# A change to a kernel

A Trainium2 kernel in raw Bass. Each change is traced through the code before it is run; then its result is given, and at the end why.

## The inputs

From the reference program:

~~~python
kernel_name = 'mk_xattn_seq_d1_seqx_r4_086c36'
~~~

The reference program's inputs, by name, type and shape:

~~~text
x: float32 [8, 256, 256]
ctx_1024: float32 [8, 77, 256]
L0_xattn_wq: float32 [256, 256]
L0_xattn_bq: float32 [256]
L0_xattn_wk: float32 [256, 256]
L0_xattn_bk: float32 [256]
L0_xattn_wv: float32 [256, 256]
L0_xattn_bv: float32 [256]
L0_xattn_wo: float32 [256, 256]
L0_xattn_bo: float32 [256]
L0_xattn_ln1_g: float32 [256]
L0_xattn_ln1_b: float32 [256]
L0_xattn_ln2_g: float32 [256]
L0_xattn_ln2_b: float32 [256]
L0_xattn_w1: float32 [256, 1024]
L0_xattn_b1: float32 [1024]
L0_xattn_w2: float32 [1024, 256]
L0_xattn_b2: float32 [256]
~~~

## The kernel

This version passes the check below. Parts that the changes do not touch are left out, as marked.

~~~python
import concourse.bass as bass
from concourse import mybir
from contextlib import ExitStack
def xattn_block_kernel(nc, x, ctx_in, wq, wk, wv, wo, w1, w2, columns, rows, out):
    f32, f16, i32 = mybir.dt.float32, mybir.dt.float16, mybir.dt.int32
    ALU, ACT, AX = mybir.AluOpType, mybir.ActivationFunctionType, mybir.AxisListType
    NBATCH, SQ, E = x.shape
    SK = ctx_in.shape[1]
    F = w1.shape[1]
    H = 16
    HD = E // H
    P = 128
    KT = E // P
    MT = F // P
    PAIRS = NBATCH // 2
    TOK = 2 * SQ
    TT = TOK // P
    NTOK = NBATCH * SQ
    CTOK = NBATCH * SK
    CSTART = [0, 128, 256, 384, CTOK - P]
    CTT = len(CSTART)
    CCH = CTOK // 2
    SK2 = 2 * SK
    NG = H // 2
    FILLS = [(0, 1, 2), (3, 4, 5), (6, 7)]
    NF = len(FILLS) * TT
    EPS = 1e-5
# ... lines 28 to 33 stand in the diff
        return 2 * ((pos % 2) * 4 + pos // 2) + slot % 2
    x_t = x.rearrange("b s e -> (b s) e").rearrange("(t p) e -> p t e", p=P)
    out_t = out.rearrange("b s e -> (b s) e").rearrange("(t p) e -> p t e", p=P)
    ctx_rows = ctx_in.rearrange("b s e -> (b s) e")
    stack = ExitStack()
    with stack:
        def sb(name, shape, dt):
            return stack.enter_context(nc.sbuf_tensor(name, shape, dt))
        def sem(name):
            return stack.enter_context(nc.semaphore(name))
        x_sb = sb("x_sb", [P, NTOK // P, E], f32)
# ... lines 45 to 51 left out
        c_sb = in_shared(f32, CTT * E, "p (t e) -> p t e", e=E)
        wraw = {n: in_shared(f32, KT * E, "p (c n) -> p c n", n=E) for n in ("q", "k", "v")}
# ... lines 54 to 56 left out
        wp = {n: sb(f"parts_{n}", [P, 2] + list(wraw[n].shape[1:]), f16) for n in wraw}
        cols = sb("cols", [P, 6 * KT + MT], f32)
        lng = {1: cols[:, 0:KT], 2: cols[:, 2 * KT:3 * KT]}
        lnb = {1: cols[:, KT:2 * KT], 2: cols[:, 3 * KT:4 * KT]}
        bcol = {"q": cols[:, 4 * KT:5 * KT], "k": cols[:, 5 * KT:6 * KT], "1": cols[:, 6 * KT:6 * KT + MT]}
        brows = sb("brows", [P, 3, E], f32)
        brow = {n: brows[:, j, :] for j, n in enumerate(("v", "o", "2"))}
        lnb1_rep = in_shared(f32, KT * P, "p (c n) -> p c n", n=P)
        bfull = {n: sb(f"bfull_{n}", [P, MT if n == "1" else KT], f32) for n in bcol}
        bscaled = {n: sb(f"bscaled_{n}", [P, KT], f32) for n in ("q", "k")}
        bv_full = sb("bv_full", [P, E], f32)
        bv_scaled = sb("bv_scaled", [P, E], f32)
# ... lines 69 to 73 left out
        scale_up = sb("scale_up", [P, 6], f32)
        scale_dn = sb("scale_dn", [P, 6], f32)
        sc_exp0 = sb("sc_exp0", [P, 1], f32)
        sc_exp = sb("sc_exp", [P, 1], f32)
        sc_vo = sb("sc_vo", [P, 1], f32)
        sc_12 = sb("sc_12", [P, 1], f32)
        COL = {"q": 0, "k": 1, "v": 2, "1": 3, "o": 4, "2": 5}
# ... lines 81 to 83 left out
        evenodd = sb("evenodd", [P, 2], f32)
        selector = sb("selector", [P, H], f16)
        zero = sb("zero", [P, 1], f32)
        c_hat = in_shared(f32, CTT * E, "p (t e) -> p t e", e=E)
        c_parts = in_shared(f16, CTT * E, "p (a t e) -> p a t e", a=2, e=E)
# ... lines 89 to 95 stand in the diff
        v_cur = sb("v_cur", [SK, 2, H, 32], f32)
        x_hat = sb("x_hat", [P, TT, E], f32)
        x_parts = sb("x_parts", [P, 2, TT, E], f16)
        xT = sb("xT", [P, 2, KT, TOK], f16)
        q_hi = sb("q_hi", [P, KT, TOK], f16)
        q_lo = sb("q_lo", [P, KT, TOK], f16)
        qpack = sb("qpack", [P, NG, TOK], f16)
# ... lines 103 to 120 left out
        def ln_buffers(n, w):
            small = {x: sb(f"ln{n}_{x}", [P, w], f32) for x in ("mean", "v", "h", "a", "b", "c", "y")}
            return dict(st=sb(f"ln{n}_st", [P, w, 6], f32), **small)
        ln_buf = {"rest": ln_buffers("rest", (PAIRS - 1) * TT), "2": ln_buffers("2", TT)}
        for n, w in (("c", CTT), ("1", TT)):
            ln_buf[n] = {x: t[:, 0:w] if x != "st" else t[:, 0:w, :] for x, t in ln_buf["rest"].items()}
# ... lines 127 to 134 stand in the diff
        ld_cols, ld_rows = sem("ld_cols"), sem("ld_rows")
        pool_const = sem("pool_const")
        consts_ready = sem("consts_ready")
        lnb_rep_ready = sem("lnb_rep_ready")
        ln_step = {n: sem(f"ln_step_{n}") for n in ("c", "1", "rest", "2")}
        hat_ready = {n: sem(f"hat_ready_{n}") for n in ("c", "1", "2")}
        hi_ready = {n: sem(f"hi_ready_{n}") for n in ("c", "1", "2", "o")}
        rest_ready = sem("rest_ready")
        centred = sem("centred")
        lo_ready = {n: sem(f"lo_ready_{n}") for n in ("c", "1", "2", "o")}
        cT_done, cT_hi, cT_lo = sem("cT_done"), sem("cT_hi"), sem("cT_lo")
        bias_mm = {"a": sem("bias_mm_a"), "b": sem("bias_mm_b")}
        gained = {"a": sem("gained_a_ready"), "b": sem("gained_b_ready")}
        amax_ready = {"a": sem("amax_ready_a"), "b": sem("amax_ready_b")}
        amax_shared = {"a": sem("amax_shared_a"), "b": sem("amax_shared_b")}
        scale_step = {"a": sem("scale_step_a"), "b": sem("scale_step_b")}
        scales_ready = {"a": sem("scales_ready_a"), "b": sem("scales_ready_b")}
# ... lines 152 to 159 stand in the diff
        q_done, qhi_ready, qlo_ready = sem("q_done"), sem("qhi_ready"), sem("qlo_ready")
        qpack_ready = sem("qpack_ready")
        s_done, smax_ready = sem("s_done"), sem("smax_ready")
        mhi_ready, m_ready, mT_done, mT_copied, m_rows = [sem(n) for n in (
            "mhi_ready", "m_ready", "mT_done", "mT_copied", "m_rows")]
        st_done, exp_done = sem("st_done"), sem("exp_done")
# ... lines 166 to 173 left out
        def wait(eng, s, value):
            if isinstance(value, int) and value <= 0:
                return
            eng.wait_ge(s, value)
        @block.sync
        def _(sp):
            for i, (lo, hi) in enumerate(((0, 4), (4, 5))):
                src = ctx_rows[0:4 * P, :].rearrange("(t p) e -> p t e", p=P) if i == 0 else \
                    ctx_rows[CTOK - P:CTOK, :].rearrange("(t p) e -> p t e", p=P)
                sp.dma_start(c_sb[:, lo:hi, :], src).then_inc(ld_c[i], 16)
# ... lines 184 to 205 stand in the diff
                    sp.wait_ge((qhi_ready, qlo_ready)[part], a * KT + KT)
                    for role in ((0, 2) if part == 0 else (1,)):
                        for j in range(4):
                            sp.dma_start(qpack[32 * role:32 * role + 32, 2 * j:2 * j + 2, :],
                                         src[32 * j:32 * j + 32, :, :]).then_inc(qpack_ready, 16)
            def store(f, t0, t1):
                for t in range(t0, t1):
                    sp.wait_ge(out_ready, f * TT + t + 1)
                    sp.dma_start(out_t[:, bass.ds(f * TT + t, 1), :], x1_res[:, t:t + 1, :]).then_inc(out_stored, 16)
# ... lines 215 to 224 left out
        def _(pool):
# ... lines 226 to 240 left out
            for first in (0, 16):
                const_step(pool.affine_select(out=selector[96:128, :], in_=selector[96:128, :],
                                              compare_op=ALU.not_equal, fill=SEL, base=-first,
                                              pattern=[[-1, H]], channel_multiplier=1))
# ... lines 245 to 260 stand in the diff
                    .then_inc(vcur_ready, 1)
                pool.wait_ge(ld_rows, 16)
                pool.wait_ge(vcur_ready, a + 1)
                wait(pool, x1_ready, a * TT)
                pool.tensor_tensor(x_res[:, :, :], x_sb[:, bass.ds(a * TT, TT), :],
                                   brow["o"][:, None, :].broadcast_to([P, TT, E]), ALU.add).then_inc(xres_ready, 1)
                pool.wait_ge(xres_ready, a + 1)
            def x1_with_bias(a):
                pool.wait_ge(x1_ready, a * TT + TT)
                wait(pool, out_stored, a * TT * 16)
                pool.tensor_tensor(x1_res[:, :, :], x1[:, :, :],
                                   brow["2"][:, None, :].broadcast_to([P, TT, E]), ALU.add).then_inc(x1res_ready, 1)
                pool.wait_ge(x1res_ready, a + 1)
            def normalise_x(a):
                pool.wait_ge(hi_ready["1"], a)
                pool.wait_ge(lo_ready["1"], a)
                pool.tensor_tensor(x_hat[:, :, :], x_sb[:, bass.ds(a * TT, TT), :],
                                   ln_buf["rest"]["mean"][:, bass.ds((a - 1) * TT, TT), None].broadcast_to([P, TT, E]),
                                   ALU.subtract).then_inc(centred, 1)
                pool.wait_ge(centred, a)
                pool.tensor_tensor(x_hat[:, :, :], x_hat[:, :, :],
                                   ln_buf["rest"]["y"][:, bass.ds((a - 1) * TT, TT), None].broadcast_to([P, TT, E]),
                                   ALU.mult).then_inc(hat_ready["1"], 1)
                pool.wait_ge(hat_ready["1"], a + 1)
                pool.wait_ge(xT_done, 2 * a)
                pool.tensor_tensor(x_parts[:, 0], x_hat[:, :, :], zero[:, :, None].broadcast_to([P, TT, E]), ALU.add)\
                    .then_inc(hi_ready["1"], 1)
                pool.wait_ge(hi_ready["1"], a + 1)
# ... lines 289 to 307 stand in the diff
        def _(act):
            def hi_part(n, a, src, dst):
                act.wait_ge(hat_ready[n], a + 1)
                act.activation(dst[:, 0], src[:, :, :], ACT.Copy).then_inc(hi_ready[n], 1)
            act.dma_start(cols[:, :], columns).then_inc(ld_cols, 16)
            act.dma_start(brows[:, :, :], rows.partition_broadcast(P)).then_inc(ld_rows, 16)
            act.wait_ge(pool_const, CONSTS)
# ... lines 315 to 342 stand in the diff
                    .then_inc(whi_ready[n], 1)
            def exps(a, s0, s1):
                for s in range(s0, s1):
                    act.wait_ge(st_done, a * NG + s + 1)
                    b0 = 2 * (s % 2)
                    act.activation(probs[:, 2 * s:2 * s + 2, :], bank[0:SK, b0:b0 + 2, :], ACT.Exp,
                                   scale=sc_exp[0:SK, :]).then_inc(exp_done, 1)
# ... lines 350 to 365 left out
            def gelus(f, m0, m1):
                for m in range(m0, m1):
                    act.wait_ge(f1_done, f * MT + m + 1)
                    if m >= 2:
                        act.wait_ge(glo_ready, f * MT + m - 1)
                    act.activation(g_full[:, m % 2, :], bank[:, 6 + m % 2, :], ACT.Gelu,
                                   bias=bfull["1"][:, m:m + 1], scale=scale_dn[:, 3:4]).then_inc(gelu_done, 1)
                    act.wait_ge(gelu_done, f * MT + m + 1)
                    act.activation(g_hi[:, m, :], g_full[:, m % 2, :], ACT.Copy, scale=scale_up[:, 3:4])\
                        .then_inc(ghi_ready, 1)
            def pair(a, mlp=True, nxt=True):
                if mlp:
# ... lines 378 to 383 stand in the diff
                if nxt:
                    queries_hi(a + 1, 1)
                exps(a, 3, 6)
                copy_o(a, 0)
                exps(a, 6, 8)
                for g in range(1, 4):
# ... lines 390 to 403 stand in the diff
            pair(PAIRS - 1, nxt=False)
            mlp_front(PAIRS - 1)
            gelus(PAIRS - 1, 0, MT)
        @block.vector
        def _(dve):
            def row_stats(n, t, src):
                dve.bn_stats(ln_buf[n]["st"][:, t, :], src).then_inc(ln_step[n], 1)
            def inv_std(n, a, tiles, between=None):
                b = ln_buf[n]
                steps = tiles + 10 + 3 * NEWTON
                at = a * steps
# ... lines 415 to 432 left out
                dve.tensor_scalar(vec("mean"), vec("a"), 0.5, None, ALU.mult).then_inc(ln_step[n], 1)
# ... lines 434 to 443 left out
                for _ in range(NEWTON):
                    results(1)
                    dve.tensor_tensor(vec("a"), vec("y"), vec("y"), ALU.mult).then_inc(ln_step[n], 1)
                    results(1)
                    dve.tensor_tensor(vec("b"), vec("a"), vec("c"), ALU.mult).then_inc(ln_step[n], 1)
                    results(1)
                    dve.scalar_tensor_tensor(vec("y"), vec("b"), 1.5, vec("y"), ALU.add, ALU.mult)\
                        .then_inc(ln_step[n], 1)
                results(0)
                assert k == steps and not between, (k, steps, between)
            def normalised(n, t, src, hat):
# ... lines 455 to 464 stand in the diff
            def lo_part(n, a, src, dst):
                dve.wait_ge(hi_ready[n], a + 1)
                dve.tensor_tensor(dst[:, 1], src[:, :, :], dst[:, 0], ALU.subtract).then_inc(lo_ready[n], 1)
            def gain(n, g, group):
                dve.wait_ge(bias_mm[group], 1)
                for c in range(KT):
                    dve.tensor_scalar(wraw[n][:, c, :], wraw[n][:, c, :], lng[g][:, c:c + 1], None, ALU.mult)\
                        .then_inc(gained[group], 1)
            def magnitude(col, group, src, axis):
                dve.tensor_reduce(amax[group][:, col:col + 1], src, axis, ALU.max, apply_absolute_value=True)\
                    .then_inc(amax_ready[group], 1)
            def scales(group, lo, hi, pairs):
                s, m = scale_step[group], amax_all[group]
                dve.wait_ge(amax_shared[group], 1)
                if group == "a":
                    dve.tensor_tensor(mag[:, 0:3], m[:, 0:3], m[:, 3:6], ALU.max).then_inc(s, 1)
                    k = 1
                else:
                    dve.tensor_tensor(mag[:, 3:4], m[:, 0:1], m[:, 3:4], ALU.max).then_inc(s, 1)
                    dve.tensor_copy(mag[:, 4:6], m[:, 1:3]).then_inc(s, 1)
                    k = 2
                dve.wait_ge(s, k)
                dve.tensor_scalar(pow2[:, lo:hi], mag[:, lo:hi], 1e-30, None, ALU.max).then_inc(s, 1)
                dve.wait_ge(s, k + 1)
                dve.tensor_scalar(inv[:, lo:hi].bitcast(i32), pow2[:, lo:hi].bitcast(i32), 0x7F800000, None,
                                  ALU.bitwise_and).then_inc(s, 1)
                dve.wait_ge(s, k + 2)
                dve.tensor_scalar(scale_dn[:, lo:hi], inv[:, lo:hi], 1.0 / 16, None, ALU.mult).then_inc(s, 1)
                dve.wait_ge(s, k + 3)
                dve.reciprocal(scale_up[:, lo:hi], scale_dn[:, lo:hi]).then_inc(s, 1)
                dve.wait_ge(s, k + 4)
            def weight_lo(n, src):
                dve.wait_ge(whi_ready[n], 1)
                dve.scalar_tensor_tensor(wp[n][:, 1].rearrange("p c n -> p (c n)"),
                                         src.rearrange("p c n -> p (c n)"), scale_up[:, COL[n]:COL[n] + 1],
                                         wp[n][:, 0].rearrange("p c n -> p (c n)"),
                                         ALU.mult, ALU.subtract).then_inc(wlo_ready[n], 1)
            dve.wait_ge(ld_cols, 16)
# ... lines 503 to 564 stand in the diff
                    t, groups = fill // len(FILLS), FILLS[fill % len(FILLS)]
                    dve.wait_ge(s_done, a * NF + fill + 1)
                    s0, s1 = 2 * groups[0], 2 * groups[-1] + 2
                    dve.tensor_reduce(smax[:, t, s0:s1],
                                      bank[:, fill % 4, 0:(s1 - s0) * SK].rearrange("p (h k) -> p h k", k=SK),
                                      AX.X, ALU.max).then_inc(smax_ready, 1)
# ... lines 571 to 628 left out
            def mlp_front(f):
                dve.wait_ge(yT_done, 2 * f + 2)
                dve.tensor_copy(yT[:, :, :, SQ:2 * SQ], transposed(1)).then_inc(yT_second, 1)
            def gelu_lo(f, m):
                dve.wait_ge(ghi_ready, f * MT + m + 1)
                dve.scalar_tensor_tensor(g_lo[:, m, :], g_full[:, m % 2, :], scale_up[:, 3:4], g_hi[:, m, :],
                                         ALU.mult, ALU.subtract).then_inc(glo_ready, 1)
            def outputs(f, t):
                if t == 0:
                    dve.wait_ge(x1res_ready, f + 1)
# ... lines 639 to 684 stand in the diff
                mlp_front(f)
                maxima(a, *range(7))
# ... lines 687 to 698 left out
                if nxt:
                    copy_xT(a + 1)
                gelu_lo(f, 7)
                if nxt:
# ... lines 703 to 708 stand in the diff
                pair(i + 1)
            pair(PAIRS - 1, nxt=False)
            mlp_front(PAIRS - 1)
            for m in range(MT):
                gelu_lo(PAIRS - 1, m)
            for t in range(TT):
                outputs(PAIRS - 1, t)
        @block.tensor
        def _(pe):
            def split_product(dst, lhs, rhs, tiles):
                terms = [(c, a, b) for c in range(tiles) for a, b in ((0, 0), (0, 1), (1, 0))]
                for n, (c, a, b) in enumerate(terms):
                    mm = pe.matmul(dst, lhs(a, c), rhs(b, c), start=(n == 0), stop=(n == len(terms) - 1))
                return mm
            pe.wait_ge(lnb_rep_ready, 1)
            for n in ("k", "v", "q"):
                pe.wait_ge(ld_w[n], 16)
# ... lines 726 to 741 stand in the diff
                for part in range(2):
                    for c in range(KT):
                        at = (part * KT + c) * P
                        tr = pe.transpose(half16(t % 4)[:, at:at + P], c_parts[:, part, t, c * P:(c + 1) * P],
# ... lines 746 to 765 stand in the diff
                        pe.wait_ge(hi, a * tiles + t % tiles + 1)
                        pe.wait_ge(lo, a * tiles + t % tiles + 1)
# ... lines 768 to 788 stand in the diff
                        pe.wait_ge(smax_ready, a * NF + fill - 3)
                    for u, g in enumerate(groups):
                        mm = pe.matmul(bank[:, fill % 4, u * SK2:(u + 1) * SK2], qpack[0:96, g, t * P:(t + 1) * P],
                                       k_cur[0:96, 2 * g:2 * g + 2, kb:kb + SK], start=True, stop=True)
                    mm.then_inc(s_done, 1)
            def max_transposed(a):
                pe.wait_ge(m_ready, a + 1)
                for t in range(TT):
                    tr = pe.transpose(half16(4)[0:32, t * P:(t + 1) * P],
                                      m_parts[:, t, :, :].rearrange("p a h -> p (a h)"), ident16[:, :])
                tr.then_inc(mT_done, 1)
            def scores_t(a, s):
# ... lines 801 to 806 left out
                for u in range(2):
                    for b in range(2):
                        mm = pe.matmul(bank[0:SK, 2 * (s % 2) + u, b * SQ:(b + 1) * SQ],
# ... lines 810 to 845 left out
            def hidden(f, m):
                if m >= 2:
                    pe.wait_ge(gelu_done, f * MT + m - 1)
                split_product(bank[:, 6 + m % 2, :], lambda part, k: wp["1"][:, part, k, m * P:(m + 1) * P],
                              lambda part, k: yT[:, part, k, :], KT).then_inc(f1_done, 1)
            def mlp_out(f, t):
                if t == 0:
                    pe.wait_ge(gelu_done, f * MT + MT)
                    pe.wait_ge(glo_ready, f * MT + MT)
                if t >= 2:
                    pe.wait_ge(out_ready, f * TT + t - 1)
# ... lines 857 to 874 stand in the diff
                    mlp_front(f)
                    hidden(f, 0)
                scores(a, 4, 5, 6)
                if mlp:
                    hidden(f, 1)
                scores(a, 7, 8, 9)
                if mlp:
# ... lines 882 to 911 left out
                transpose_parts(o_parts, hi_ready["o"], lo_ready["o"], a, TT, onT_done)
                output_projection(a)
                if mlp:
                    mlp_out(f, 2)
                    mlp_out(f, 3)
                if nxt:
# ... lines 918 to 923 stand in the diff
            pe.wait_ge(wlo_ready["2"], 1)
            with pe.Fori(0, PAIRS - 2) as i:
                pair(i + 1)
            pair(PAIRS - 1, nxt=False)
            mlp_front(PAIRS - 1)
            for m in range(MT):
                hidden(PAIRS - 1, m)
# ... lines 931 to 951 left out
~~~

## The check

Each version is built for the chip and then run in the instruction-level simulator with its race detector on. The run must end, and the outputs must be finite and agree with the reference within bounds. A version can fail by a data race, a semaphore race, a deadlock, NaN or inf, wrong values, a read of memory that it has not written, or a refusal by the build. The simulator fills memory that was never written with NaN and refuses most reads of bytes that still belong to an earlier tile. The race detector takes semaphore waits and drains, with what follows from them, as order. Queue order serves between TensorE's matmuls and transposes, except in the row-tile case below; on another engine it does not order a compute instruction's write after an earlier compute instruction's read, whatever the distance. It also counts as data races, when nothing orders them, two engines on one PSUM bank and 32-partition quadrant, reads included; two matmuls from different row tiles of one tiling mode into one bank and quadrant; and two Pool instructions in which different Q7 cores both read or both write the same 16 partitions, the cores being counted from each operand's start partition. A wait on an engine's compute instruction covers its earlier compute instructions. Most reads of SBUF or PSUM bytes last written under another tensor's name are refused, padding included.

## Change 1, to the kernel above

~~~diff
--- before.py
+++ after.py
@@ -28,6 +28,7 @@
     SEL = 32768.0
     RSQRT_SEED = float(0x5F3759DF)
     NEWTON = 3
+    K_BANKS = (6, 7, 4, 5)
     CONSTS = 13
     def head_of(slot):
         pos = slot // 2
@@ -89,7 +90,7 @@
         cT = in_shared(f16, KT * CTOK, "p (a k n) -> p a k n", a=2, k=KT)
         k_hi = in_shared(f16, KT * CTOK // 2, "p (k n) -> p k n", k=KT)
         k_lo = in_shared(f16, KT * CTOK // 2, "p (k n) -> p k n", k=KT)
-        pack = sb("pack", [P, H, CTOK], f16)
+        pack = sb("pack", [P, NG, CTOK], f16)
         kpack = pack[0:96, :, :]
         v_all = sb("v_all", [SK, NBATCH, E], f32)
         k_cur = sb("k_cur", [P, H, SK2], f16)
@@ -127,8 +128,8 @@
         bank = stack.enter_context(nc.psum_tensor("bank", [P, 8, 512], f32))
         def half16(b):
             return bank[:, b, :].bitcast(f16)
-        def transposed(half):
-            return half16(4 + half).rearrange("p (a k n) -> p a k n", a=2, k=KT)
+        def transposed(half, first=4):
+            return half16(first + half).rearrange("p (a k n) -> p a k n", a=2, k=KT)
         ld_c = [sem(f"ld_c{i}") for i in range(2)]
         ld_x = [sem(f"ld_x{i}") for i in range(PAIRS)]
         ld_w = {n: sem(f"ld_w{n}") for n in wraw}
@@ -152,8 +153,8 @@
         whi_ready = {n: sem(f"whi_{n}") for n in wraw}
         wlo_ready = {n: sem(f"wlo_{n}") for n in wraw}
         k_mm, khi_ready, klo_ready = sem("k_mm"), sem("khi_ready"), sem("klo_ready")
-        kpack_loaded, kpack_masked = sem("kpack_loaded"), sem("kpack_masked")
-        v_mm, v_ready = sem("v_mm"), sem("v_ready")
+        kpack_loaded = sem("kpack_loaded")
+        v_mm, v_copied, v_ready = sem("v_mm"), sem("v_copied"), sem("v_ready")
         kcur_ready, vcur_ready = sem("kcur_ready"), sem("vcur_ready")
         xres_ready, x1res_ready = sem("xres_ready"), sem("x1res_ready")
         xT_done, xT_ready = sem("xT_done"), sem("xT_ready")
@@ -184,22 +185,21 @@
             for n, w in (("k", wk), ("v", wv), ("q", wq)):
                 sp.dma_start(wraw[n][:, :, :], w.rearrange("(c p) n -> p c n", p=P)).then_inc(ld_w[n], 16)
             sp.dma_start(x_sb[:, 0:TT, :], x_t[:, 0:TT, :]).then_inc(ld_x[0], 16)
+            sp.dma_start(wraw["1"][:, :, :], w1.rearrange("(c p) n -> p c n", p=P)).then_inc(ld_w["1"], 16)
             for hh in range(2):
                 for c1 in range(2):
                     src = wo.rearrange("(c k h r) n -> c h r k n", c=2, k=2, h=2)[c1, hh]
                     at = hh * 64 + c1 * 32
                     sp.dma_start(wraw["o"][at:at + 32, :, :], src).then_inc(ld_w["o"], 16)
-            sp.dma_start(wraw["1"][:, :, :], w1.rearrange("(c p) n -> p c n", p=P)).then_inc(ld_w["1"], 16)
             sp.dma_start(wraw["2"][:, :, :], w2.rearrange("(c p) n -> p c n", p=P)).then_inc(ld_w["2"], 16)
-            for part, src in ((0, k_hi), (1, k_lo)):
-                for j in range(4):
-                    sp.wait_ge(khi_ready, 2 * KT) if part == 0 else sp.wait_ge(klo_ready, 2 * KT)
-                    for role in ((0, 1) if part == 0 else (2,)):
-                        for u in range(2):
-                            dst = kpack[32 * role:32 * role + 32, 4 * j + u:4 * j + u + 3:2, :]
-                            sp.dma_start(dst, src[32 * j:32 * j + 32, :, :]).then_inc(kpack_loaded, 16)
             for i in range(1, PAIRS):
                 sp.dma_start(x_sb[:, i * TT:(i + 1) * TT, :], x_t[:, i * TT:(i + 1) * TT, :]).then_inc(ld_x[i], 16)
+            for part, src in ((0, k_hi), (1, k_lo)):
+                sp.wait_ge((khi_ready, klo_ready)[part], 2 * KT)
+                for j in range(4):
+                    for role in ((0, 1) if part == 0 else (2,)):
+                        sp.dma_start(kpack[32 * role:32 * role + 32, 2 * j:2 * j + 2, :],
+                                     src[32 * j:32 * j + 32, :, :]).then_inc(kpack_loaded, 16)
             def pack_q(a):
                 wait(sp, st_done, a * NG)
                 for part, src in ((0, q_hi), (1, q_lo)):
@@ -245,16 +245,12 @@
             const_step(pool.memset(zero[:, :], 0.0))
             const_step(pool.memset(v_cur[:, :, :, :], 0.0))
             const_step(pool.memset(v_cur[:, :, :, HD:HD + 1], 1.0))
-            for g in ("a", "b"):
+            def share_magnitudes(g):
                 pool.wait_ge(amax_ready[g], 6 if g == "a" else 4)
                 pool.partition_all_reduce(amax_all[g][:, :], amax[g][:, :], P,
                                           bass.bass_isa.ReduceOp.max).then_inc(amax_shared[g], 1)
                 pool.wait_ge(amax_shared[g], 1)
-            def copy_kv(a):
-                wait(pool, st_done, a * NG)
-                pool.tensor_copy(k_cur[0:96, :, :].bitcast(i32),
-                                 kpack[:, :, bass.ds(a * SK2, SK2)].bitcast(i32)).then_inc(kcur_ready, 1)
-                pool.wait_ge(kcur_ready, a + 1)
+            def copy_v(a):
                 wait(pool, pv_done, a * 4)
                 pool.tensor_copy(v_cur[:, :, :, 0:HD],
                                  v_all[:, bass.ds(2 * a, 2), :].rearrange("p b (h d) -> p b h d", h=H))\
@@ -289,19 +285,33 @@
                 pool.tensor_tensor(x_parts[:, 1], x_hat[:, :, :], x_parts[:, 0], ALU.subtract)\
                     .then_inc(lo_ready["1"], 1)
                 pool.wait_ge(lo_ready["1"], a + 1)
-            pool.wait_ge(kpack_masked, 2)
-            pool.wait_ge(v_ready, NBATCH // 2)
+            share_magnitudes("a")
+            pool.wait_ge(bias_mm["b"], 1)
+            for c in range(KT):
+                pool.tensor_scalar(wraw["1"][:, c, :], wraw["1"][:, c, :], lng[2][:, c:c + 1], None, ALU.mult)\
+                    .then_inc(gained["b"], 1)
+                pool.wait_ge(gained["b"], c + 1)
+            pool.wait_ge(scales_ready["a"], 1)
+            for b in range(NBATCH // 2):
+                pool.wait_ge(v_copied, b + 1)
+                pool.tensor_tensor(v_all[:, 2 * b:2 * b + 2, :], v_all[:, 2 * b:2 * b + 2, :],
+                                   bv_scaled[0:SK, None, :].broadcast_to([SK, 2, E]), ALU.add).then_inc(v_ready, 1)
+                pool.wait_ge(v_ready, b + 1)
             pool.wait_ge(ld_rows, 16)
             for i in range(PAIRS):
                 pool.wait_ge(ld_x[i], 16)
-            copy_kv(0)
-            pool.wait_ge(rest_ready, 1)
-            normalise_x(1)
-            copy_kv(1)
+            share_magnitudes("b")
+            copy_v(0)
+            pool.wait_ge(scales_ready["b"], 1)
+            for n in ("1", "2"):
+                pool.tensor_scalar(wp[n][:, 0], wraw[n][:, :, :], scale_up[:, COL[n]:COL[n] + 1], None, ALU.mult)\
+                    .then_inc(whi_ready[n], 1)
+                pool.wait_ge(whi_ready[n], 1)
+            copy_v(1)
             x1_with_bias(0)
             with pool.Fori(0, PAIRS - 2) as i:
                 normalise_x(i + 2)
-                copy_kv(i + 2)
+                copy_v(i + 2)
                 x1_with_bias(i + 1)
             x1_with_bias(PAIRS - 1)
         @block.scalar
@@ -315,28 +325,29 @@
             act.activation(k_cur[96:128, :, :], selector[96:128, :, None].broadcast_to([32, H, SK2]),
                            ACT.Copy).then_inc(consts_ready, 1)
             hi_part("c", 0, c_hat, c_parts)
-            for n in ("k", "v", "q"):
-                if n == "k":
-                    act.wait_ge(scales_ready["a"], 1)
-                    act.wait_ge(gained["a"], 2 * KT + KT)
-                act.activation(wp[n][:, 0], wraw[n][:, :, :], ACT.Copy, scale=scale_up[:, COL[n]:COL[n] + 1])\
-                    .then_inc(whi_ready[n], 1)
             for t in range(CTT):
                 act.wait_ge(cT_done, t + 1)
                 act.activation(cT[:, 0, :, t * P:CSTART[t] + P],
                                half16(t % 4)[:, 0:2 * P].rearrange("p (k n) -> p k n", k=KT)
                                [:, :, t * P - CSTART[t]:], ACT.Copy)\
                     .then_inc(cT_hi, 1)
+            act.wait_ge(scales_ready["a"], 1)
+            act.wait_ge(gained["a"], 3 * KT)
+            for n in ("k", "q", "v"):
+                if n == "q":
+                    hi_part("1", 0, x_hat, x_parts)
+                act.activation(wp[n][:, 0], wraw[n][:, :, :], ACT.Copy, scale=scale_up[:, COL[n]:COL[n] + 1])\
+                    .then_inc(whi_ready[n], 1)
             for h in range(KT):
                 for c in range(2):
                     act.wait_ge(k_mm, 2 * h + c + 1)
-                    act.activation(k_hi[:, h, c * CCH:(c + 1) * CCH], bank[:, 4 + 2 * h + c, 0:CCH], ACT.Identity,
+                    act.activation(k_hi[:, h, c * CCH:(c + 1) * CCH], bank[:, K_BANKS[2 * h + c], 0:CCH], ACT.Identity,
                                    bias=bscaled["k"][:, h:h + 1]).then_inc(khi_ready, 1)
-            def queries_hi(a, h):
+            def queries_hi(a, h, first=4):
                 if h == 0:
                     wait(act, qpack_ready, a * 12 * 16)
                 act.wait_ge(q_done, a * KT + h + 1)
-                act.activation(q_hi[:, h, :], bank[:, 4 + h, :], ACT.Identity, bias=bscaled["q"][:, h:h + 1])\
+                act.activation(q_hi[:, h, :], bank[:, first + h, :], ACT.Identity, bias=bscaled["q"][:, h:h + 1])\
                     .then_inc(qhi_ready, 1)
             def weights_b(n):
                 act.activation(wp[n][:, 0], wraw[n][:, :, :], ACT.Copy, scale=scale_up[:, COL[n]:COL[n] + 1])\
@@ -378,6 +389,8 @@
                     mlp_front(a - 1)
                     gelus(a - 1, 0, MT)
                 exps(a, 0, 2)
+                if not mlp:
+                    hi_part("1", 1, x_hat, x_parts)
                 if nxt:
                     queries_hi(a + 1, 0)
                 exps(a, 2, 3)
@@ -390,14 +403,14 @@
                     copy_o(a, g)
                 back(a)
                 split_y(a)
-            act.wait_ge(hat_ready["1"], 1)
-            act.activation(x_parts[:, 0], x_hat[:, :, :], ACT.Copy).then_inc(hi_ready["1"], 1)
-            queries_hi(0, 0)
-            queries_hi(0, 1)
+            queries_hi(0, 0, first=2)
+            queries_hi(0, 1, first=2)
+            for b in range(NBATCH // 2):
+                act.wait_ge(v_mm, b + 1)
+                act.activation(v_all[:, 2 * b:2 * b + 2, :], bank[0:SK, b, :].rearrange("p (b n) -> p b n", b=2),
+                               ACT.Copy).then_inc(v_copied, 1)
             act.wait_ge(scales_ready["b"], 1)
-            act.wait_ge(gained["b"], KT)
-            for n in ("o", "1", "2"):
-                weights_b(n)
+            weights_b("o")
             pair(0, mlp=False)
             with act.Fori(0, PAIRS - 2) as i:
                 pair(i + 1)
@@ -455,10 +468,7 @@
                 b = ln_buf[n]
                 return dve.tensor_scalar(hat[:, t, :], src, b["mean"][:, t:t + 1], b["y"][:, t:t + 1],
                                          ALU.subtract, ALU.mult)
-            def layer_norm(n, src, tiles, hat):
-                for t in range(tiles):
-                    row_stats(n, t, src(t))
-                inv_std(n, 0, tiles)
+            def all_normalised(n, src, tiles, hat):
                 for t in range(tiles):
                     ins = normalised(n, t, src(t), hat)
                 ins.then_inc(hat_ready[n], 1)
@@ -503,62 +513,70 @@
             dve.tensor_copy(lnb1_rep[:, :, :], lnb[1][:, :, None].broadcast_to([P, KT, P])).then_inc(lnb_rep_ready, 1)
             dve.wait_ge(ld_c[0], 16)
             dve.wait_ge(ld_c[1], 16)
-            layer_norm("c", lambda t: c_sb[:, t, :], CTT, c_hat)
+            for t in range(CTT):
+                row_stats("c", t, c_sb[:, t, :])
+            inv_std("c", 0, CTT)
+            all_normalised("c", lambda t: c_sb[:, t, :], CTT, c_hat)
+            dve.wait_ge(ld_x[0], 16)
+            for t in range(TT):
+                row_stats("1", t, x_sb[:, t, :])
+            lo_part("c", 0, c_hat, c_parts)
             for n in ("k", "v", "q"):
                 gain(n, 1, "a")
             dve.wait_ge(gained["a"], 3 * KT)
             for n in ("q", "k", "v"):
                 magnitude(COL[n], "a", wraw[n][:, :, :], AX.XY)
-            dve.wait_ge(ld_cols, 16)
-            dve.tensor_tensor(bfull["q"][:, :], bank[:, 0, 0:KT], bcol["q"][:, :], ALU.add).then_inc(consts_ready, 1)
-            dve.tensor_tensor(bfull["k"][:, :], bank[:, 0, KT:2 * KT], bcol["k"][:, :], ALU.add)\
+            dve.tensor_tensor(bfull["q"][:, :], bank[:, 6, 0:KT], bcol["q"][:, :], ALU.add).then_inc(consts_ready, 1)
+            dve.tensor_tensor(bfull["k"][:, :], bank[:, 6, KT:2 * KT], bcol["k"][:, :], ALU.add)\
                 .then_inc(consts_ready, 1)
             dve.wait_ge(ld_rows, 16)
-            dve.tensor_tensor(bv_full[:, :], bank[:, 1, 0:E], brow["v"][:, :], ALU.add).then_inc(consts_ready, 1)
+            dve.tensor_tensor(bv_full[:, :], bank[:, 5, 0:E], brow["v"][:, :], ALU.add).then_inc(consts_ready, 1)
             dve.wait_ge(consts_ready, 4)
             magnitude(3, "a", bfull["q"][:, :], AX.X)
             magnitude(4, "a", bfull["k"][:, :], AX.X)
             magnitude(5, "a", bv_full[:, :], AX.X)
-            lo_part("c", 0, c_hat, c_parts)
             dve.wait_ge(pool_const, CONSTS)
             for u in range(2):
                 dve.tensor_reduce(evenodd[:, u:u + 1], blocks[:, u:8:2], AX.X, ALU.add).then_inc(consts_ready, 1)
-            scales("a", 0, 3, None)
-            for n in ("q", "k"):
-                dve.tensor_scalar(bscaled[n][:, :], bfull[n][:, :], scale_up[:, COL[n]:COL[n] + 1], None, ALU.mult)
-            dve.tensor_scalar(bv_scaled[:, :], bv_full[:, :], scale_up[:, 2:3], None, ALU.mult)
-            dve.tensor_tensor(sc_exp0[:, :], scale_dn[:, 0:1], scale_dn[:, 1:2], ALU.mult)\
-                .then_inc(scales_ready["a"], 1)
-            dve.wait_ge(scales_ready["a"], 1)
-            dve.tensor_scalar(sc_exp[:, :], sc_exp0[:, :], float(HD) ** -0.5, None, ALU.mult)\
-                .then_inc(scales_ready["a"], 1)
-            for n in ("k", "v", "q"):
-                weight_lo(n, wraw[n][:, :, :])
+            def scales_a():
+                scales("a", 0, 3, None)
+                for n in ("q", "k"):
+                    dve.tensor_scalar(bscaled[n][:, :], bfull[n][:, :], scale_up[:, COL[n]:COL[n] + 1], None, ALU.mult)
+                dve.tensor_scalar(bv_scaled[:, :], bv_full[:, :], scale_up[:, 2:3], None, ALU.mult)
+                dve.tensor_tensor(sc_exp0[:, :], scale_dn[:, 0:1], scale_dn[:, 1:2], ALU.mult)\
+                    .then_inc(scales_ready["a"], 1)
+                dve.wait_ge(scales_ready["a"], 1)
+                dve.tensor_scalar(sc_exp[:, :], sc_exp0[:, :], float(HD) ** -0.5, None, ALU.mult)\
+                    .then_inc(scales_ready["a"], 1)
+            inv_std("1", 0, TT, {9: scales_a})
             for t in range(CTT):
                 dve.wait_ge(cT_hi, t + 1)
                 dve.tensor_copy(cT[:, 1, :, t * P:CSTART[t] + P],
                                 half16(t % 4)[:, 2 * P:4 * P].rearrange("p (k n) -> p k n", k=KT)
                                 [:, :, t * P - CSTART[t]:]).then_inc(cT_lo, 1)
-            for h in range(KT):
-                for c in range(2):
-                    dve.wait_ge(khi_ready, 2 * h + c + 1)
-                    dve.scalar_tensor_tensor(k_lo[:, h, c * CCH:(c + 1) * CCH], bank[:, 4 + 2 * h + c, 0:CCH],
-                                             bscaled["k"][:, h:h + 1], k_hi[:, h, c * CCH:(c + 1) * CCH],
-                                             ALU.add, ALU.subtract).then_inc(klo_ready, 1)
-            dve.wait_ge(ld_x[0], 16)
-            layer_norm("1", lambda t: x_sb[:, t, :], TT, x_hat)
-            for b in range(NBATCH // 2):
-                dve.wait_ge(v_mm, b + 1)
-                dve.tensor_tensor(v_all[:, 2 * b:2 * b + 2, :], bank[0:SK, b, :].rearrange("p (b n) -> p b n", b=2),
-                                  bv_scaled[0:SK, None, :].broadcast_to([SK, 2, E]), ALU.add).then_inc(v_ready, 1)
+            weight_lo("k", wraw["k"][:, :, :])
+            all_normalised("1", lambda t: x_sb[:, t, :], TT, x_hat)
+            def keys_lo(kk):
+                h, c = kk // 2, kk % 2
+                dve.wait_ge(khi_ready, kk + 1)
+                dve.scalar_tensor_tensor(k_lo[:, h, c * CCH:(c + 1) * CCH], bank[:, K_BANKS[kk], 0:CCH],
+                                         bscaled["k"][:, h:h + 1], k_hi[:, h, c * CCH:(c + 1) * CCH],
+                                         ALU.add, ALU.subtract).then_inc(klo_ready, 1)
             lo_part("1", 0, x_hat, x_parts)
-            def copy_xT(a):
+            keys_lo(0)
+            weight_lo("q", wraw["q"][:, :, :])
+            keys_lo(1)
+            keys_lo(2)
+            keys_lo(3)
+            weight_lo("v", wraw["v"][:, :, :])
+            def copy_xT(a, first=4):
                 for half in range(2):
                     dve.wait_ge(xT_done, 2 * a + half + 1)
-                    dve.tensor_copy(xT[:, :, :, half * SQ:(half + 1) * SQ], transposed(half)).then_inc(xT_ready, 1)
-            def queries_lo(a, h):
+                    dve.tensor_copy(xT[:, :, :, half * SQ:(half + 1) * SQ], transposed(half, first))\
+                        .then_inc(xT_ready, 1)
+            def queries_lo(a, h, first=4):
                 dve.wait_ge(qhi_ready, a * KT + h + 1)
-                dve.scalar_tensor_tensor(q_lo[:, h, :], bank[:, 4 + h, :], bscaled["q"][:, h:h + 1],
+                dve.scalar_tensor_tensor(q_lo[:, h, :], bank[:, first + h, :], bscaled["q"][:, h:h + 1],
                                          q_hi[:, h, :], ALU.add, ALU.subtract).then_inc(qlo_ready, 1)
             def maxima(a, *fills):
                 for fill in fills:
@@ -639,46 +657,54 @@
                 dve.wait_ge(f2_done, f * TT + t + 1)
                 dve.scalar_tensor_tensor(x1_res[:, t, :], bank[:, 6 + t % 2, 0:E], sc_12[:, :], x1_res[:, t, :],
                                          ALU.mult, ALU.add).then_inc(out_ready, 1)
-            copy_xT(0)
-            queries_lo(0, 0)
-            queries_lo(0, 1)
-            dve.wait_ge(kpack_loaded, 24 * 16)
+            def mask_k(a):
+                wait(dve, st_done, a * NG)
+                for u in range(2):
+                    dve.tensor_scalar(k_cur[0:96, u:H:2, :], kpack[:, :, bass.ds(a * SK2, SK2)],
+                                      evenodd[0:96, u:u + 1], None, ALU.mult).then_inc(kcur_ready, 1)
+            copy_xT(0, first=0)
+            queries_lo(0, 0, first=2)
+            queries_lo(0, 1, first=2)
+            for i in range(1, PAIRS):
+                dve.wait_ge(ld_x[i], 16)
+            for t in range((PAIRS - 1) * TT):
+                row_stats("rest", t, x_sb[:, TT + t, :])
             dve.wait_ge(consts_ready, 6)
-            for u in range(2):
-                dve.tensor_scalar(kpack[:, u:H:2, :], kpack[:, u:H:2, :], evenodd[0:96, u:u + 1], None, ALU.mult)\
-                    .then_inc(kpack_masked, 1)
-            dve.wait_ge(ld_cols, 16)
-            gain("1", 2, "b")
-            dve.wait_ge(gained["b"], KT)
-            magnitude(0, "b", wraw["1"][:, :, :], AX.XY)
+            dve.wait_ge(kpack_loaded, 12 * 16)
+            mask_k(0)
             dve.wait_ge(ld_w["o"], 64)
             magnitude(1, "b", wraw["o"][:, :, :], AX.XY)
             dve.wait_ge(ld_w["2"], 16)
             magnitude(2, "b", wraw["2"][:, :, :], AX.XY)
+            dve.wait_ge(bias_mm["b"], 1)
             dve.wait_ge(ld_cols, 16)
-            dve.tensor_tensor(bfull["1"][:, :], bank[:, 6, 0:MT], bcol["1"][:, :], ALU.add).then_inc(consts_ready, 1)
+            dve.tensor_tensor(bfull["1"][:, :], bank[:, 7, 0:MT], bcol["1"][:, :], ALU.add).then_inc(consts_ready, 1)
             dve.wait_ge(consts_ready, 7)
             magnitude(3, "b", bfull["1"][:, :], AX.X)
+            dve.wait_ge(gained["b"], KT)
+            magnitude(0, "b", wraw["1"][:, :, :], AX.XY)
+            inv_std("rest", 0, (PAIRS - 1) * TT)
+            dve.tensor_copy(ln_buf["rest"]["h"][:, :], ln_buf["rest"]["y"][:, :]).then_inc(rest_ready, 1)
             maxima(0, *range(NF))
             max_scaled(0)
             max_rows(0)
+            for t in range(TT):
+                ins = dve.tensor_scalar(x_hat[:, t, :], x_sb[:, TT + t, :], ln_buf["rest"]["mean"][:, t:t + 1],
+                                        ln_buf["rest"]["y"][:, t:t + 1], ALU.subtract, ALU.mult)
+            ins.then_inc(hat_ready["1"], 1)
             scales("b", 3, 6, None)
             dve.tensor_tensor(sc_vo[:, :], scale_dn[:, 2:3], scale_dn[:, 4:5], ALU.mult)
             dve.tensor_tensor(sc_12[:, :], scale_dn[:, 3:4], scale_dn[:, 5:6], ALU.mult)\
                 .then_inc(scales_ready["b"], 1)
-            for i in range(1, PAIRS):
-                dve.wait_ge(ld_x[i], 16)
-            for t in range((PAIRS - 1) * TT):
-                row_stats("rest", t, x_sb[:, TT + t, :])
-            inv_std("rest", 0, (PAIRS - 1) * TT)
-            dve.tensor_copy(ln_buf["rest"]["h"][:, :], ln_buf["rest"]["y"][:, :]).then_inc(rest_ready, 1)
             dve.wait_ge(scales_ready["b"], 1)
+            lo_part("1", 1, x_hat, x_parts)
             weight_lo("o", wraw["o"][:, :, :])
             copy_xT(1)
             queries_lo(1, 0)
             queries_lo(1, 1)
-            for n in ("1", "2"):
-                weight_lo(n, wraw[n][:, :, :])
+            weight_lo("1", wraw["1"][:, :, :])
+            mask_k(1)
+            weight_lo("2", wraw["2"][:, :, :])
             back(0)
             def pair(a, nxt=True):
                 f = a - 1
@@ -703,6 +729,8 @@
                     queries_lo(a + 1, 0)
                     queries_lo(a + 1, 1)
                 outputs(f, 0)
+                if nxt:
+                    mask_k(a + 1)
                 back(a, lambda: outputs(f, 1), {9: lambda: outputs(f, 2)})
                 outputs(f, 3)
             with dve.Fori(0, PAIRS - 2) as i:
@@ -726,16 +754,15 @@
             for j, n in enumerate(("q", "k")):
                 for h in range(KT):
                     for c in range(KT):
-                        pe.matmul(bank[:, 0, j * KT + h:j * KT + h + 1], wraw[n][:, c, h * P:(h + 1) * P],
+                        pe.matmul(bank[:, 6, j * KT + h:j * KT + h + 1], wraw[n][:, c, h * P:(h + 1) * P],
                                   lnb[1][:, c:c + 1], start=(c == 0), stop=(c == KT - 1))
             for c in range(KT):
-                mm = pe.matmul(bank[:, 1, 0:E], lnb1_rep[:, c, :], wraw["v"][:, c, :],
+                mm = pe.matmul(bank[:, 5, 0:E], lnb1_rep[:, c, :], wraw["v"][:, c, :],
                                start=(c == 0), stop=(c == KT - 1))
             mm.then_inc(bias_mm["a"], 1)
             pe.wait_ge(pool_const, 4)
             pe.wait_ge(hi_ready["c"], 1)
             pe.wait_ge(lo_ready["c"], 1)
-            pe.wait_ge(consts_ready, 4)
             for t in range(CTT):
                 if t >= 4:
                     pe.wait_ge(cT_lo, t - 3)
@@ -746,20 +773,7 @@
                                           ident16[:, :])
                 tr.then_inc(cT_done, 1)
             pe.wait_ge(cT_lo, CTT)
-            pe.wait_ge(wlo_ready["k"], 1)
-            for h in range(KT):
-                for c in range(2):
-                    split_product(bank[:, 4 + 2 * h + c, 0:CCH],
-                                  lambda part, k: wp["k"][:, part, k, h * P:(h + 1) * P],
-                                  lambda part, k: cT[:, part, k, c * CCH:(c + 1) * CCH], KT).then_inc(k_mm, 1)
-            pe.wait_ge(wlo_ready["v"], 1)
-            for b in range(NBATCH):
-                mm = split_product(bank[0:SK, b // 2, (b % 2) * E:(b % 2 + 1) * E],
-                                   lambda part, k: cT[:, part, k, b * SK:(b + 1) * SK],
-                                   lambda part, k: wp["v"][:, part, k, :], KT)
-                if b % 2:
-                    mm.then_inc(v_mm, 1)
-            def transpose_parts(parts, hi, lo, a, tiles, done):
+            def transpose_parts(parts, hi, lo, a, tiles, done, first=4):
                 for t in range(TT):
                     half = t // 2
                     if tiles == TT or t == 0:
@@ -768,21 +782,47 @@
                     for part in range(2):
                         for c in range(KT):
                             at = (t % 2) * P
-                            tr = pe.transpose(transposed(half)[:, part, c, at:at + P],
+                            tr = pe.transpose(transposed(half, first)[:, part, c, at:at + P],
                                               parts[:, part, t, c * P:(c + 1) * P], ident16[:, :])
                     if t % 2:
                         tr.then_inc(done, 1)
-            def queries(a):
+            def queries(a, first=4):
                 pe.wait_ge(xT_ready, 2 * a + 2)
                 for h in range(KT):
-                    split_product(bank[:, 4 + h, :], lambda part, k: wp["q"][:, part, k, h * P:(h + 1) * P],
+                    split_product(bank[:, first + h, :], lambda part, k: wp["q"][:, part, k, h * P:(h + 1) * P],
                                   lambda part, k: xT[:, part, k, :], KT).then_inc(q_done, 1)
+            pe.wait_ge(wlo_ready["k"], 1)
+            pe.wait_ge(consts_ready, 6)
+            for h in range(KT):
+                for c in range(2):
+                    split_product(bank[:, K_BANKS[2 * h + c], 0:CCH],
+                                  lambda part, k: wp["k"][:, part, k, h * P:(h + 1) * P],
+                                  lambda part, k: cT[:, part, k, c * CCH:(c + 1) * CCH], KT).then_inc(k_mm, 1)
+            transpose_parts(x_parts, hi_ready["1"], lo_ready["1"], 0, 1, xT_done, first=0)
+            pe.wait_ge(wlo_ready["q"], 1)
+            queries(0, first=2)
+            pe.wait_ge(klo_ready, 2 * KT)
+            pe.wait_ge(ld_w["1"], 16)
+            pe.wait_ge(ld_cols, 16)
+            for m in range(MT):
+                for c in range(KT):
+                    mm = pe.matmul(bank[:, 7, m:m + 1], wraw["1"][:, c, m * P:(m + 1) * P], lnb[2][:, c:c + 1],
+                                   start=(c == 0), stop=(c == KT - 1))
+            mm.then_inc(bias_mm["b"], 1)
+            pe.wait_ge(wlo_ready["v"], 1)
+            pe.wait_ge(qlo_ready, KT)
+            for b in range(NBATCH):
+                mm = split_product(bank[0:SK, b // 2, (b % 2) * E:(b % 2 + 1) * E],
+                                   lambda part, k: cT[:, part, k, b * SK:(b + 1) * SK],
+                                   lambda part, k: wp["v"][:, part, k, :], KT)
+                if b % 2:
+                    mm.then_inc(v_mm, 1)
             def scores(a, *fills):
                 for fill in fills:
                     t, groups = fill // len(FILLS), FILLS[fill % len(FILLS)]
                     kb = t // (TT // 2) * SK
                     if fill == 0:
-                        pe.wait_ge(kcur_ready, a + 1)
+                        pe.wait_ge(kcur_ready, 2 * a + 2)
                         pe.wait_ge(qpack_ready, (a + 1) * 12 * 16)
                         wait(pe, x1_ready, a * TT)
                     if fill >= 4:
@@ -857,18 +897,6 @@
                 split_product(bank[:, 6 + t % 2, 0:E],
                               lambda part, k: (g_hi, g_lo)[part][:, k, t * P:(t + 1) * P],
                               lambda part, k: wp["2"][:, part, k, :], MT).then_inc(f2_done, 1)
-            pe.wait_ge(v_ready, NBATCH // 2)
-            pe.wait_ge(wlo_ready["q"], 1)
-            pe.wait_ge(klo_ready, 2 * KT)
-            transpose_parts(x_parts, hi_ready["1"], lo_ready["1"], 0, 1, xT_done)
-            queries(0)
-            pe.wait_ge(ld_w["1"], 16)
-            pe.wait_ge(ld_cols, 16)
-            for m in range(MT):
-                for c in range(KT):
-                    mm = pe.matmul(bank[:, 6, m:m + 1], wraw["1"][:, c, m * P:(m + 1) * P], lnb[2][:, c:c + 1],
-                                   start=(c == 0), stop=(c == KT - 1))
-            mm.then_inc(bias_mm["b"], 1)
             def pair(a, mlp=True, nxt=True):
                 f = a - 1
                 if mlp:
@@ -918,6 +946,7 @@
                     scores(a + 1, 0, 1, 2, 3)
                 if mlp:
                     pe.wait_ge(out_ready, a * TT)
+            pe.wait_ge(v_copied, NBATCH // 2)
             scores(0, 0, 1, 2, 3)
             pair(0, mlp=False)
             pe.wait_ge(wlo_ready["1"], 1)
~~~

### Trace

1. Hunks in order.
 - Constant `K_BANKS = (6, 7, 4, 5)`.
 - `pack` goes from H to NG entries.
 - `transposed` gains `first`.
 - Semaphores: `kpack_masked` goes, `v_copied` comes.
 - SP: `wraw["1"]` loads earlier; 12 pack DMAs instead of 24, after the x loads.
 - Pool: `share_magnitudes`; `copy_kv` becomes `copy_v`. New work is the gain of w1, the V bias, and `wp["1"]`/`wp["2"]` high parts. `normalise_x(1)` and the wait on `rest_ready` go.
 - ACT: high weights after the cT copies, K in `K_BANKS`, first queries in banks 2 and 3, V copies, `hi_part("1", 1)`.
 - DVE: layer norms split, `scales_a` inside `inv_std("1")`, `mask_k`, pair 1's `x_hat`, `lo_part("1", 1)`.
 - PE: bias products in banks 6 and 5, K, then x transposes in 0 and 1, queries in 2 and 3, w1 bias in 7, V in 0 to 3. `scores` waits `kcur_ready` at 2a+2.

2. Sizes. `CSTART` has five entries and `CTT = 5`, so CTOK lies above 512 and at most 640. `v_mm` covers NBATCH//2 banks from bank 0. In the printed loops `Fori(0, PAIRS - 2)` runs at `i = 0` whenever PAIRS is at least 3. Banks 0 to 3 for V suggest NBATCH = 8 and PAIRS = 4, which gives two trips.

3. PSUM start-up. Do the K products overwrite bias results still being read? DVE reads bank 6 and bank 5 for `bfull` and `bv_full`, with increments to `consts_ready`. PE has `pe.wait_ge(consts_ready, 6)` before K. The count is 1 from ACT, 3 from the bias adds and 2 from `evenodd`, giving 6. Closed.

4. Banks 0 to 3. PE waits `cT_lo` at 5 before the x transposes in banks 0 and 1; each `cT_lo` copy followed the matching `cT_hi`. Queries in 2 and 3 follow `xT_ready` 2. V waits `qlo_ready` at KT, and `qlo` follows `qhi`. Scores wait `v_copied` at NBATCH//2. Bank 7's w1 bias waits `klo_ready` 2*KT. No two engines meet in these banks.

5. Pack. `kpack_loaded` receives 4*2 + 4*1 = 12 DMAs, and DVE waits 12*16, the full total. Each mask pass writes `k_cur[0:96, u:H:2, :]`, eight entries, against eight in `kpack`. `kcur_ready` becomes 2 per pair, matching `2 * a + 2`. `mask_k(1)` waits `st_done` NG before overwriting `k_cur`. These counts agree.

6. Start-up cycles. Pool's `share_magnitudes("a")` needs six DVE increments: three weights and three biases, all before `scales_a` waits on `amax_shared`. Pool then waits `bias_mm["b"]`, which PE reaches after the queries and `klo_ready`; DVE and ACT supply those without Pool. Pool's gain brings `gained["b"]` to KT, releasing DVE's `magnitude(0, "b", ...)`. Group b's four magnitudes come before `maxima(0, ...)`, so `amax_shared["b"]` follows. The V bias needs `v_copied`, which ACT gives after PE's V products. The wait on `ld_cols` behind Pool's use of `lng[2]` is carried by PE's wait before `bias_mm["b"]`. No cycle here.

7. LN buffers. "c", "1" and "rest" share `mean` and `y`. Between the reads by `normalised("c")` and the writes of `inv_std("1")` stands `lo_part("c")`, which waits on ACT's `hi_ready`, itself after `hat_ready["c"]`. Likewise `lo_part("1", 0)` stands before `inv_std("rest")`. Pair 1's write of `x_hat` comes after DVE's `xT_done` waits, and PE had waited on `lo_ready["1"]` 1, so the earlier reads are ordered too.

8. Pair 1's parts. ACT's `hi_part("1", 1)` waits `hat_ready["1"]` 2, supplied by DVE; `hi_ready["1"]` becomes 2. DVE's `lo_part("1", 1)` brings `lo_ready["1"]` to 2. It depends on ACT passing `exps(0, 0, 2)`, which needs `st_done` 2. DVE's `max_rows(0)` precedes it, and `scales_ready["b"]` is already incremented, so ACT can get there. The PE lines of `scores_t` are partly left out.

9. What did the removed `normalise_x(1)` supply? Its increments were:
 - `hat_ready["1"]`: replaced by DVE (count 2).
 - `hi_ready["1"]`: replaced by ACT (2).
 - `lo_ready["1"]`: replaced by DVE (2).
 - `centred`: nothing in the diff adds an increment.
 The body is unchanged: `.then_inc(centred, 1)` followed by `pool.wait_ge(centred, a)`.

10. Before the change: a=1 raised `centred` to 1 and waited for 1; a=2 raised it to 2 and waited for 2. After it the first call is `normalise_x(i + 2)` with i = 0, so a = 2. `hi_ready["1"]` and `lo_ready["1"]` at 2 let it in, the subtract runs, and `centred` goes 0 to 1. Then `pool.wait_ge(centred, 2)`. The only later increment is in the next trip, behind this same wait. Could a hidden line increment `centred`? The diff shows all changes, and no printed line outside `normalise_x` touches it. An extra source in the old code would have made the wait at a pass without its own subtract, so none is to be expected.

11. Consequences. Pool stops in its first loop trip. `hat_ready["1"]` never reaches 3, so x_parts for pair 2 are never made. PE's transposes for pair 2 wait on `hi_ready["1"]` 3, then DVE and ACT wait for scores, and the output of later pairs is never stored. The run cannot end.

12. The removed `rest_ready` wait, for completeness: Pool reads `mean` and `y` of "rest" only after `hi_ready["1"]` 2, which follows DVE's `hat_ready`, which follows `inv_std("rest")`. Ordered. Pool's `wp["1"]` and `wp["2"]` writes are each followed by a wait, and DVE's `weight_lo` waits on `whi_ready`.

13. Weighing: the stall on `centred` is certain on every schedule. No earlier race was found in the printed lines; in_shared placements are left out and remain a small doubt. The forecast is a hang in Pool's first loop trip.

Verdict before the run: it deadlocks (chance of passing: 4 in 100).

### Result

The version deadlocked.

~~~text
DeadlockException: Deadlock detected!
simulate(): machine quiescent with 7 timeline(s) still parked — deadlock:
  Core 0: PL waits for an instruction of its own.
  The program has branches, so an instruction said to be still to come may never run.
  Core 0: PL is stuck at I-305 (RegisterAlu, just before kernel.py:277): centred (Sem129) is 1 and must be >= 2. PL I-285 (TensorTensor, kernel.py:273) adds 1 on each pass of its loop, and PL is stuck in that loop at I-305.
  Core 0: DVE is stuck at I-1229 (TensorCopy, kernel.py:575): xT_done (Sem172) is 4 and must be >= 5. PE I-2197 (Matmult, kernel.py:785) would add 1, but comes 8 instructions after I-2189, where PE is stuck; 1 more instruction would add to it.
  Core 0: ACT is stuck at I-530 (Activation, kernel.py:350): q_done (Sem174) is 4 and must be >= 5. PE I-2216 (Matmult, kernel.py:749) would add 1, but comes 23 instructions after I-2189, where PE is stuck; 1 more instruction would add to it.
  Core 0: SP is stuck at I-3084 (FusedRegOps, just before kernel.py:214): out_ready (Sem205) is 0 and must be >= 1. DVE I-1248 (TensorScalarPtr, kernel.py:658) would add 1, but comes 8 instructions after I-1229, where DVE is stuck; 11 more instructions would add to it.
  Core 0: PE is stuck at I-2189 (EventSemaphore, just before kernel.py:785): hi_ready_1 (Sem125) is 2 and must be >= 3. PL I-312 (TensorTensor, kernel.py:282) would add 1, but comes 4 instructions after I-305, where PL is stuck.
~~~

## Trying a fix

Step 10 found this fault: PL at I-305 is `pool.wait_ge(centred, a)` with a = 2, while I-285 has raised `centred` only to 1. With `normalise_x(1)` gone, call a has a - 1 increments, so its wait must ask for a - 1.

~~~diff
--- before.py
+++ after.py
@@ -274,5 +274,5 @@
                                    ln_buf["rest"]["mean"][:, bass.ds((a - 1) * TT, TT), None].broadcast_to([P, TT, E]),
                                    ALU.subtract).then_inc(centred, 1)
-                pool.wait_ge(centred, a)
+                pool.wait_ge(centred, a - 1)
                 pool.tensor_tensor(x_hat[:, :, :], x_hat[:, :, :],
                                    ln_buf["rest"]["y"][:, bass.ds((a - 1) * TT, TT), None].broadcast_to([P, TT, E]),
~~~

The calls have a = 2, 3 and so on, and their subtracts bring `centred` to 1, 2 and so on, exactly a - 1, so the multiply still waits for its own subtract. The other counts of `normalise_x` stand: DVE and ACT supply pair 1's increments. The loop never completed before, so a race there or in left-out lines, such as the shared buffers, may have been hidden; that is the main risk. Chance of passing: 82 in 100.

The patched version passed the check.

The run confirms that the stall on `centred` is gone and that the left-out lines, including the `in_shared` placements, hide no fault that this check reports; the patched version was not run on a chip. The patch cures the fault: the multiply still waits for its own call's subtract, and no overlap or part of the change is given up. The printed code shows no other wait that needs the same mend.

## Why change 1 failed

The deciding rule comes from counting in the code: a wait above every increment that can come before it never ends. Before the change, the call for pair 1 ahead of the loop made the number of subtracts equal to the pair index. A chip would hang too (not run); the Trainium skill's page on debugging hangs lists unsatisfiable semaphore waits as a usual cause.

The trace in hindsight. The forecast was right, and by the real cause; steps 9 and 10 decided it.

Step 11 is false in "then DVE and ACT wait for scores": DVE waits for `xT_done` at 5 (it is 4), ACT for `q_done` at 5 (it is 4).

Step 2's pair count rested on a guess from the bank numbers. Step 8 rested partly on the left-out lines of `scores_t`, and step 13 left the `in_shared` placements open. The patched version's pass settles for the checker that no further fault is reported there; it settles nothing about the chip.

To carry over. When a call is peeled off or moved to another engine, list every semaphore that it incremented, including those used only inside its own body, and recompute each wait written in terms of the loop index for the first remaining call.
